# A change to a kernel

A Trainium2 kernel in Tile. Each change is traced through the code before it is run; then its result is given, and at the end why.

## The inputs

From the reference program:

~~~python
kernel_name = 'mk_cond_seq_d2_seqx_r2_c563f6'
~~~

The reference program's inputs, by name, type and shape:

~~~text
x: float32 [8, 512, 512]
cond_2048: float32 [8, 1024]
mask_BxSx1_fk1: float32 [8, 512, 1]
mask_BxS_ff1: float32 [8, 512]
L0_cond_ln_w: float32 [512]
L0_cond_ln_b: float32 [512]
L0_cond_Wq: float32 [512, 512]
L0_cond_bq: float32 [512]
L0_cond_Wk: float32 [512, 512]
L0_cond_bk: float32 [512]
L0_cond_Wv: float32 [512, 512]
L0_cond_bv: float32 [512]
L0_cond_W_emb: float32 [1024, 1024]
L0_cond_b_emb: float32 [1024]
L0_cond_ln2_w: float32 [512]
L0_cond_ln2_b: float32 [512]
L0_cond_W_out: float32 [512, 512]
L0_cond_b_out: float32 [512]
L1_cond_norm_w: float32 [512]
L1_cond_norm_b: float32 [512]
L1_cond_q_w: float32 [512, 512]
L1_cond_q_b: float32 [512]
L1_cond_k_w: float32 [512, 512]
L1_cond_k_b: float32 [512]
L1_cond_v_w: float32 [512, 512]
L1_cond_v_b: float32 [512]
L1_cond_emb_w: float32 [1024, 1024]
L1_cond_emb_b: float32 [1024]
L1_cond_sb_norm_w: float32 [512]
L1_cond_sb_norm_b: float32 [512]
L1_cond_out_w: float32 [512, 512]
L1_cond_out_b: float32 [512]
~~~

## The kernel

This version passes the check below.

~~~python
from contextlib import ExitStack
from itertools import chain, islice
import concourse.bass as bass
import concourse.tile as tile
from concourse import mybir
from concourse.masks import make_identity
from concourse._compat import with_exitstack
F32 = mybir.dt.float32
F32R = mybir.dt.float32r
AF = mybir.ActivationFunctionType
ALU = mybir.AluOpType
AX = mybir.AxisListType
B, S, D, TE = 8, 512, 512, 1024
P = 128
NC = S // P
ND = D // P
EPS = 1e-5
MASK = 1.0e6
MM = 216
TR = 107
COL = {}
_n = 0
for _l in ("L0", "L1"):
    for _k, _w in (("ln_w", 4), ("ln_b", 4), ("ln2_w", 4), ("ln2_b", 4), ("b_emb", 8)):
        COL[_l, _k] = _n
        _n += _w
for _l in ("L0", "L1"):
    COL[_l, "mask"] = _n
    _n += 32
@with_exitstack
def kernel_body(ctx: ExitStack, tc: tile.TileContext, x, cond, mask0, mask1, w0, w1, out):
    nc = tc.nc
    layers = {"L0": w0, "L1": w1}
    masks = {"L0": mask0, "L1": mask1}
    const = ctx.enter_context(tc.tile_pool(name="const", bufs=1))
    wp = ctx.enter_context(tc.tile_pool(name="wp", bufs=1))
    sb = ctx.enter_context(tc.tile_pool(name="sb", bufs=2))
    sm = ctx.enter_context(tc.tile_pool(name="sm", bufs=2))
    ps = ctx.enter_context(tc.tile_pool(name="ps", bufs=2, space=bass.MemoryType.PSUM))
    dr = ctx.enter_context(tc.tile_pool(name="dr", bufs=1, space=bass.MemoryType.DRAM))
    BUFS = {"xc": 4, "xT": 16, "v": 6, "A": 12, "hl": 2, "yT": 4, "y": 3, "aux": 1, "stk": 4}
    BANKS = {"mm": 2, "S": 2, "ST": 2, "a": 1, "d": 1}
    def big(tag, name, dtype=F32, shape=(P, 512)):
        return sb.tile(list(shape), dtype, name=name, tag=tag, bufs=BUFS[tag])
    def bank(tag, name, parts=P):
        return ps.tile([parts, 512], F32, name=name, tag=tag, bufs=BANKS[tag])
    def mm_bank(name):
        return bank("mm", name)
    def chunk(i):
        return slice(i * P, (i + 1) * P)
    full = slice(0, 512)
    ident = const.tile([P, P], F32, name="ident")
    make_identity(nc, ident)
    mhalf = const.tile([P, NC], F32, name="mhalf")
    nc.gpsimd.memset(mhalf, -0.5)
    rows = big("y", "rows", shape=(P, P))
    nc.vector.memset(rows, 0.0)
    for l in ("L0", "L1"):
        for k, n in (("ln_w", 4), ("ln_b", 4), ("ln2_w", 4), ("ln2_b", 4), ("b_emb", 8)):
            r = COL[l, k]
            nc.scalar.dma_start(rows[r : r + n, :], layers[l][k].rearrange("(r c) -> r c", c=P))
        r = COL[l, "mask"]
        nc.scalar.dma_start(rows[r : r + 32, :], masks[l].rearrange("b (c p) -> (b c) p", p=P))
    cps = mm_bank("cps")
    nc.tensor.transpose(cps[:, :P], rows, ident)
    cols = const.tile([P, P], F32, name="cols")
    nc.vector.tensor_copy(cols, cps[:, :P])
    def col(l, k, i):
        c = COL[l, k] + i
        return cols[:, c : c + 1]
    sel = const.tile([P, 2, P], F32R, name="sel")
    nc.gpsimd.memset(sel.bitcast(F32), 0.0)
    nc.gpsimd.memset(sel[0:2, 0].bitcast(F32), 1.0)
    nc.gpsimd.memset(sel[64:66, 1].bitcast(F32), 1.0)
    selq, selv = sel[:, 0, :], sel[:, 1, :]
    sel8 = const.tile([P, 8], F32, name="sel8")
    nc.vector.tensor_reduce(
        sel8, ident.rearrange("p (c b) -> p b c", c=4)[:, 0:8, :], AX.X, ALU.add
    )
    eg = const.tile([P, 4, 32], F32, name="eg")
    nc.gpsimd.memset(eg, 0.0)
    for g in range(4):
        nc.gpsimd.memset(eg[:, g, g : g + 1], 1.0)
    mbd = {}
    for l in ("L0", "L1"):
        mrow = big("y", f"mrow{l}", shape=(B, 512))
        nc.scalar.dma_start(mrow, masks[l])
        nc.vector.tensor_scalar(mrow, mrow, -1.0, MASK, ALU.add, ALU.mult)
        mhl = big("hl", f"mhl{l}", F32R, (B, 2, 512))
        nc.vector.tensor_copy(mhl[:, 0, :], mrow)
        nc.vector.tensor_tensor(mhl[:, 1, :], mrow, mhl[:, 0, :].bitcast(F32), ALU.subtract)
        mbd[l] = dr.tile([B, 2, 512], F32, name=f"mbd{l}")
        nc.scalar.dma_start(mbd[l], mhl.bitcast(F32))
    W = {"L0": {}, "L1": {}}
    def load_w(l, k):
        raw = big("stk", f"raw{l}{k}", shape=(P, ND, 512))
        nc.sync.dma_start(raw, layers[l][k].rearrange("(j p) e -> p j e", p=P))
        W[l]["raw" + k] = raw
    def split_w(l, k):
        raw = W[l]["raw" + k]
        W[l][k] = ([], [])
        for j in range(ND):
            hi = wp.tile([P, 512], F32R, name=f"{l}{k}h{j}", tag=f"{k}h{j}")
            lo = wp.tile([P, 512], F32R, name=f"{l}{k}l{j}", tag=f"{k}l{j}")
            if k == "Wo":
                nc.scalar.copy(hi, raw[:, j, :])
                nc.vector.tensor_tensor(lo, raw[:, j, :], hi.bitcast(F32), ALU.subtract)
            else:
                sc = col(l, "ln_w", j)
                nc.scalar.activation(hi, raw[:, j, :], AF.Copy, scale=sc)
                nc.vector.scalar_tensor_tensor(
                    lo, raw[:, j, :], sc, hi.bitcast(F32), ALU.mult, ALU.subtract
                )
            W[l][k][0].append(hi)
            W[l][k][1].append(lo)
    def prep_bias(l):
        w = layers[l]
        lnb32 = big("y", f"lnb32{l}", shape=(P, ND, 32))
        nc.gpsimd.memset(lnb32, 0.0)
        for j in range(ND):
            nc.gpsimd.tensor_copy(lnb32[:, j, 0:1], col(l, "ln_b", j))
        bf = big("y", f"bf{l}", shape=(96, 512))
        nc.gpsimd.memset(bf, 0.0)
        for i, k in enumerate(("bq", "bk", "bv")):
            nc.gpsimd.dma_start(bf[32 * i : 32 * i + 1, :], w[k].unsqueeze(0))
        bps = bank("a", f"bps{l}", 96)
        for i, k in ((1, "Wk"), (2, "Wv"), (0, "Wq")):
            for j in range(ND):
                nc.tensor.matmul(
                    bps[32 * i : 32 * i + 32, :],
                    lnb32[:, j, :],
                    W[l]["raw" + k][:, j, :],
                    start=(j == 0),
                    stop=(j == ND - 1),
                )
        nc.vector.tensor_tensor(bf, bps, bf, ALU.add)
        if l == "L1":
            bt = bank("S", "bt")
            for g in range(4):
                nc.tensor.transpose(bt[:, 96 * g : 96 * g + 96], bf[:, chunk(g)], ident[:96, :96])
            bc = const.tile([P, 4, 2], F32, name="bcol")
            nc.vector.tensor_copy(
                bc, bt[:, 0:384].rearrange("p (g c e) -> p g c e", g=4, c=3)[:, :, 0:2, 0]
            )
            W[l]["bcol"] = bc
        W[l]["bf"] = bf
    def prep_bias_rows(l):
        bf = W[l].pop("bf")
        bhl = const.tile([P, 512], F32R, name=f"bhl{l}", tag="bhl")
        nc.gpsimd.memset(bhl.bitcast(F32), 0.0)
        nc.vector.tensor_copy(bhl[0:96], bf)
        nc.gpsimd.memset(bhl[96:98].bitcast(F32), 1.0)
        blo = big("y", f"blo{l}", F32R, (96, 512))
        nc.vector.tensor_tensor(blo, bf, bhl[0:96].bitcast(F32), ALU.subtract)
        for i in range(3):
            nc.gpsimd.dma_start(
                bhl[32 * i + 1 : 32 * i + 2].bitcast(F32), blo[32 * i : 32 * i + 1].bitcast(F32)
            )
        W[l]["bhl"] = bhl
    def load_bo(l):
        bo = const.tile([P, 512], F32, name=f"bo{l}", tag="bo")
        nc.sync.dma_start(bo, layers[l]["bo"].partition_broadcast(P))
        W[l]["bo"] = bo
    silT = const.tile([P, 8, 32], F32, name="silT")
    def prep_cond():
        cs = big("hl", "cs", shape=(B, TE))
        nc.scalar.dma_start(cs, cond)
        nc.scalar.activation(cs, cs, AF.Silu)
        cp = mm_bank("cp")
        for kb in range(8):
            nc.tensor.transpose(cp[:, 8 * kb : 8 * kb + 8], cs[:, chunk(kb)], ident[:8, :8])
        nc.gpsimd.memset(silT, 0.0)
        nc.vector.tensor_copy(silT[:, :, 0:8], cp[:, 0:64].rearrange("p (k b) -> p k b", k=8))
    def prep_emb(l):
        ssb = []
        for h in range(2):
            ep = mm_bank(f"ep{l}{h}")
            for t in range(2):
                raw = big("stk", f"we{l}{h}{t}", shape=(P, 4, 512))
                nc.sync.dma_start(
                    raw,
                    layers[l]["W_emb"][512 * t : 512 * t + 512, 512 * h : 512 * h + 512].rearrange(
                        "(k p) e -> p k e", p=P
                    ),
                )
                for cg in range(4):
                    nc.tensor.matmul(
                        ep[32 * cg : 32 * cg + 32, :], silT[:, 4 * t + cg, :], raw[:, cg, :],
                        start=(t == 0), stop=(t == 1),
                    )
            ev = big("y", f"ev{l}{h}")
            nc.vector.tensor_copy(ev, ep)
            sp = mm_bank(f"sp{l}{h}")
            for j in range(ND):
                nc.tensor.matmul(sp[:, 8 * j : 8 * j + 8], ev[:, chunk(j)], sel8, start=True, stop=True)
            t = const.tile([P, ND, 8], F32, name=f"emb{l}{h}")
            for j in range(ND):
                nc.vector.tensor_scalar(
                    t[:, j, :], sp[:, 8 * j : 8 * j + 8], col(l, "b_emb", 4 * h + j), None, ALU.add
                )
            ssb.append(t)
        sc = const.tile([P, ND, 8], F32, name=f"sc{l}")
        sh = const.tile([P, ND, 8], F32, name=f"sh{l}")
        nc.vector.tensor_scalar(ssb[0], ssb[0], 1.0, None, ALU.add)
        for j in range(ND):
            nc.vector.tensor_scalar(sc[:, j, :], ssb[0][:, j, :], col(l, "ln2_w", j), None, ALU.mult)
            nc.vector.scalar_tensor_tensor(
                sh[:, j, :], ssb[0][:, j, :], col(l, "ln2_b", j), ssb[1][:, j, :], ALU.mult, ALU.add
            )
        W[l]["sc"], W[l]["sh"] = sc, sh
    def normalize(srcs, tag):
        s = tag[0]
        mv = sm.tile([P, NC, 2], F32, name=f"mv{tag}", tag="mv" + s)
        for c in range(NC):
            st = sm.tile([P, 6], F32, name=f"st{tag}{c}", tag="st" + s)
            nc.vector.bn_stats(st, srcs[c])
            nc.vector.bn_aggr(mv[:, c, :], st)
        ve = sm.tile([P, NC], F32, name=f"ve{tag}", tag="ve" + s)
        nc.gpsimd.tensor_scalar(ve, mv[:, :, 1], 1.0, EPS, ALU.mult, ALU.add)
        rstd = sm.tile([P, NC], F32, name=f"rs{tag}", tag="rs" + s)
        nc.gpsimd.tensor_tensor(rstd, ve, mhalf, ALU.pow)
        nm = sm.tile([P, NC], F32, name=f"nm{tag}", tag="nm" + s)
        nc.gpsimd.tensor_scalar(nm, mv[:, :, 0], -1.0, 0.0, ALU.mult, ALU.add)
        for c in range(NC):
            nc.gpsimd.tensor_scalar(
                srcs[c], srcs[c], nm[:, c : c + 1], rstd[:, c : c + 1], ALU.add, ALU.mult
            )
    st = {}
    def load_x(l, b, src):
        xs = []
        for c in range(NC):
            xt = big("xc", f"x{l}{b}{c}")
            nc.sync.dma_start(xt, src[chunk(c), :])
            xs.append(xt)
        normalize(xs, f"f{l}{b}")
        st[l, "xs", b] = xs
    def run(gen):
        for _ in gen:
            pass
    def mix(a, b, na, nb):
        a, b = iter(a), iter(b)
        live = [True, True]
        while any(live):
            for i, (g, n) in enumerate(((a, na), (b, nb))):
                for _ in range(n):
                    c = next(g, None)
                    if c is None:
                        live[i] = False
                        break
                    yield c
    def transpose_x(l, b, tag="mm"):
        xs = st.pop((l, "xs", b))
        hi, lo = [], []
        for j in range(ND):
            tp = bank(tag, f"xp{l}{b}{j}")
            for c in range(NC):
                nc.tensor.transpose(tp[:, chunk(c)], xs[c][:, chunk(j)], ident)
                yield TR
            h = big("xT", f"xh{l}{b}{j}", F32R)
            o = big("xT", f"xl{l}{b}{j}", F32R)
            nc.scalar.copy(h, tp)
            nc.vector.tensor_tensor(o, tp, h.bitcast(F32), ALU.subtract)
            hi.append(h)
            lo.append(o)
        st[l, "xT", b] = (hi, lo)
    def project(pt, left, right, lsl, rsl, extra=None):
        n = 3 * ND + (extra is not None)
        i = 0
        for a, r in ((0, 0), (0, 1), (1, 0)):
            for j in range(ND):
                nc.tensor.matmul(
                    pt, left[a][j][:, lsl], right[r][j][:, rsl], start=(i == 0), stop=(i == n - 1)
                )
                i += 1
                yield MM
        if extra is not None:
            nc.tensor.matmul(pt, extra[0], extra[1], start=False, stop=True)
            yield MM
    def values(l, b):
        vs = []
        for c in range(NC):
            vp = mm_bank(f"vp{l}{b}{c}")
            yield from project(vp, st[l, "xT", b], W[l]["Wv"], chunk(c), full, (selv, W[l]["bhl"]))
            t = big("v", f"v{l}{b}{c}")
            nc.scalar.activation(t, vp, AF.Copy, scale=col(l, "mask", 4 * b + c))
            vs.append(t)
        st[l, "v", b] = vs
    def hidden(l, b, tag="mm"):
        ys = st.pop((l, "ys", b))
        sc, sh = W[l]["sc"], W[l]["sh"]
        hh, hl = [], []
        for j in range(ND):
            tp = bank(tag, f"hp{l}{b}{j}")
            for c in range(NC):
                nc.tensor.transpose(tp[:, chunk(c)], ys[c][:, chunk(j)], ident)
                yield TR
            h = big("xT", f"hh{l}{b}{j}", F32R)
            o = big("xT", f"hl{l}{b}{j}", F32R)
            f = big("y", f"sl{l}{b}{j}")
            nc.scalar.activation(f, tp, AF.Silu, bias=sh[:, j, b : b + 1], scale=sc[:, j, b : b + 1])
            nc.vector.tensor_copy(h, f)
            nc.vector.tensor_tensor(o, f, h.bitcast(F32), ALU.subtract)
            hh.append(h)
            hl.append(o)
        st[l, "h", b] = (hh, hl)
    def output(l, b, res, dst):
        h = st.pop((l, "h", b))
        for c in range(NC):
            xr = big("y", f"xr{l}{b}{c}")
            nc.sync.dma_start(xr, res[chunk(c), :])
            nc.gpsimd.tensor_tensor(xr, xr, W[l]["bo"], ALU.add)
            op = mm_bank(f"op{l}{b}{c}")
            yield from project(op, h, W[l]["Wo"], chunk(c), full)
            nc.vector.tensor_tensor(xr, xr, op, ALU.add)
            nc.sync.dma_start(dst[chunk(c), :], xr)
    x1 = [dr.tile([S, D], F32, name=f"x1_{b}") for b in range(B)]
    def l0_k(b):
        kr = big("hl", f"kr{b}", F32R)
        nc.gpsimd.memset(kr.bitcast(F32), 0.0)
        nc.gpsimd.memset(kr[32:34].bitcast(F32), 1.0)
        nc.gpsimd.dma_start(kr[96:98].bitcast(F32), mbd["L0"][b])
        ks = sm.tile([P, 4], F32, name=f"ks{b}", tag="ks")
        ke = []
        for i in range(4):
            kp = mm_bank(f"kp{b}{i}")
            yield from project(kp, W["L0"]["Wk"], st["L0", "xT", b], chunk(i), full, (W["L0"]["bhl"][:, chunk(i)], kr))
            nm = sm.tile([P, 1], F32, name=f"km{b}{i}", tag="km")
            nc.vector.tensor_reduce(nm, kp, AX.X, ALU.max, negate=True)
            t = big("A", f"ke{b}{i}")
            nc.scalar.activation(t, kp, AF.Exp, bias=nm, accum_out=ks[:, i : i + 1])
            ke.append(t)
        rk = sm.tile([P, 4], F32, name=f"rk{b}", tag="rk")
        nc.vector.reciprocal(rk, ks)
        st["ke", b], st["rk", b] = ke, rk
    def l0_kn(b):
        ke = st.pop(("ke", b))
        kn = []
        for c in range(NC):
            tp = bank("S", f"kt{b}{c}")
            for i in range(4):
                nc.tensor.transpose(tp[:, chunk(i)], ke[i][:, chunk(c)], ident)
                yield TR
            t = big("A", f"kn{b}{c}")
            nc.scalar.copy(t, tp)
            kn.append(t)
        st["kn", b] = kn
    def l0_att(b):
        kn, vs, rk = st.pop(("kn", b)), st.pop(("L0", "v", b)), st.pop(("rk", b))
        at = bank("a", f"at{b}")
        for i in range(4):
            for c in range(NC):
                for u in range(2):
                    h = slice(P * i + 64 * u, P * i + 64 * u + 64)
                    nc.tensor.matmul(
                        at[64 * u : 64 * u + 64, 64 * i : 64 * i + 64],
                        kn[c][:, h],
                        vs[c][:, h],
                        start=(c == 0),
                        stop=(c == NC - 1),
                    )
        ab = big("hl", f"ab{b}", shape=(P, 4, 130))
        nc.gpsimd.memset(ab, 0.0)
        nc.gpsimd.memset(ab[0:64, :, 128:129], 1.0)
        nc.gpsimd.memset(ab[64:128, :, 129:130], 1.0)
        at4 = at[:, 0:256].rearrange("p (i e) -> p i e", i=4)
        for u in range(2):
            r = slice(64 * u, 64 * u + 64)
            nc.vector.tensor_tensor(
                ab[r, :, r], at4[r], rk[r].unsqueeze(2).broadcast_to([64, 4, 64]), ALU.mult
            )
        st["ab", b] = ab
    def l0_q(b):
        qe = []
        for c in range(NC):
            qp = mm_bank(f"qp{b}{c}")
            yield from project(qp, st["L0", "xT", b], W["L0"]["Wq"], chunk(c), full, (selq, W["L0"]["bhl"]))
            q3 = qp.rearrange("p (h d) -> p h d", h=8)
            qm = sm.tile([P, 8], F32, name=f"qm{b}{c}", tag="qm")
            nc.vector.tensor_reduce(qm, q3, AX.X, ALU.max)
            t = big("A", f"qe{b}{c}")
            nc.vector.tensor_tensor(
                t.rearrange("p (h d) -> p h d", h=8), q3, qm.unsqueeze(2).broadcast_to([P, 8, 64]), ALU.subtract
            )
            nc.scalar.activation(t, t, AF.Exp)
            qe.append(t)
        st["qe", b] = qe
    def l0_y(b):
        qe, ab = st.pop(("qe", b)), st.pop(("ab", b))
        qt = []
        for i in range(4):
            tp = bank("S", f"qt{b}{i}")
            for c in range(NC):
                nc.tensor.transpose(tp[:, chunk(c)], qe[c][:, chunk(i)], ident)
                yield TR
            t = big("yT", f"qT{b}{i}")
            nc.scalar.copy(t, tp)
            qt.append(t)
        ys = []
        for c in range(NC):
            y = big("xT", f"yL0{b}{c}")
            for hf in range(2):
                yp = bank("ST", f"yp{b}{c}{hf}")
                for u in range(2):
                    i = 2 * hf + u
                    nc.tensor.matmul(
                        yp[:, 130 * u : 130 * u + 130], qt[i][:, chunk(c)], ab[:, i, :], start=True, stop=True
                    )
                    yield MM
                y3 = yp[:, 0:260].rearrange("p (u e) -> p u e", u=2)
                rd = sm.tile([P, 2, 2], F32, name=f"rd{b}{c}{hf}", tag="rd")
                nc.vector.reciprocal(rd, y3[:, :, 128:130])
                nc.vector.tensor_tensor(
                    y[:, 256 * hf : 256 * hf + 256].rearrange("p (u h d) -> p u h d", u=2, h=2),
                    y3[:, :, 0:128].rearrange("p u (h d) -> p u h d", h=2),
                    rd.unsqueeze(3).broadcast_to([P, 2, 2, 64]),
                    ALU.mult,
                )
            ys.append(y)
        normalize(ys, f"bL0{b}")
        st["L0", "ys", b] = ys
    qst, kst = [], []
    def l1_init():
        for i in range(2):
            q = big("stk", f"qst{i}", F32R, (106, 4, 512))
            k = big("stk", f"kst{i}", F32R, (106, 4, 512))
            nc.gpsimd.memset(q[96:98].bitcast(F32), 1.0)
            qst.append(q)
            kst.append(k)
        kc = const.tile([8, 4], F32, name="kc")
        nc.vector.tensor_reduce(kc, ident[0:8, 0:8].rearrange("p (j t) -> p j t", t=2), AX.X, ALU.add)
        for j in range(4):
            t = big("y", f"kc{j}", F32R, (8, 512))
            nc.vector.tensor_copy(t, kc[:, j : j + 1].broadcast_to([8, 512]))
            for i in range(2):
                nc.sync.dma_start(kst[i][98:106, j, :].bitcast(F32), t.bitcast(F32))
    def l1_qk(G):
        b, g = divmod(G, 4)
        for k, bi in (("Wk", 1), ("Wq", 0)):
            pp = mm_bank(f"pp{k}{G}")
            yield from project(pp, W["L1"][k], st["L1", "xT", b], chunk(g), full)
            hl = big("hl", f"hl{k}{G}", F32R, (P, 2, 512))
            bias = W["L1"]["bcol"][:, g, bi : bi + 1]
            nc.scalar.activation(hl[:, 0, :], pp, AF.Identity, bias=bias)
            nc.vector.scalar_tensor_tensor(
                hl[:, 1, :], pp, bias, hl[:, 0, :].bitcast(F32), ALU.add, ALU.subtract
            )
            n = 98 if k == "Wk" else 96
            d = dr.tile([n, 4, 512], F32, name=f"d{k}{G}", tag=f"d{k}", bufs=8)
            order = (0, 1, 0) if k == "Wq" else (0, 0, 1)
            for i, o in enumerate(order):
                nc.sync.dma_start(
                    d[32 * i : 32 * i + 32].rearrange("p j n -> j p n"), hl[:, o, :].bitcast(F32)
                )
            if k == "Wk":
                nc.sync.dma_start(d[96:98], mbd["L1"][b].unsqueeze(1).broadcast_to([2, 4, 512]))
            st["d", k, G] = d
    def l1_stack(G):
        nc.sync.dma_start(kst[G % 2][0:98].bitcast(F32), st.pop(("d", "Wk", G)))
        nc.sync.dma_start(qst[G % 2][0:96].bitcast(F32), st.pop(("d", "Wq", G)))
    def l1_max(G):
        q, k = qst[G % 2], kst[G % 2]
        nm = sm.tile([P, NC, 4], F32, name=f"nm{G}", tag="nm4")
        for c in range(NC):
            for j in range(4):
                sp = bank("S", f"s{G}{c}{j}")
                nc.tensor.matmul(sp, q[0:98, j, chunk(c)], k[0:98, j, :], start=True, stop=True)
                nc.vector.tensor_reduce(nm[:, c, j : j + 1], sp, AX.X, ALU.max, negate=True)
                yield
        mi = sm.tile([P, NC, 4, 2], F32R, name=f"mi{G}", tag="mi")
        nc.vector.tensor_copy(mi[:, :, :, 0], nm)
        nc.vector.tensor_tensor(mi[:, :, :, 1], nm, mi[:, :, :, 0].bitcast(F32), ALU.subtract)
        mp = bank("S", f"mp{G}", 32)
        nc.tensor.transpose(mp[:, :P], mi.bitcast(F32).rearrange("p c j t -> p (c j t)"), ident)
        aux = big("aux", f"aux{G}", F32R, (32, P))
        nc.scalar.copy(aux, mp[:, :P])
        for c in range(NC):
            nc.sync.dma_start(
                q[98:106, :, chunk(c)].bitcast(F32),
                aux[8 * c : 8 * c + 8].bitcast(F32).unsqueeze(1).broadcast_to([8, 4, P]),
            )
    def l1_att(G):
        b, g = divmod(G, 4)
        q, k = qst[G % 2], kst[G % 2]
        if g == 0:
            st["den", b] = bank("d", f"den{b}")
            st["yT", b] = []
        st["yp", G] = bank("a", f"yT{G}")
        st["acc", G] = []
        for m in range(NC):
            cur = []
            for j in range(4):
                sp = bank("ST", f"t{G}{m}{j}")
                nc.tensor.matmul(sp, k[:, j, chunk(m)], q[:, j, :], start=True, stop=True)
                e = big("A", f"e{G}{m}{j}")
                nc.scalar.activation(e, sp, AF.Exp)
                cur.append(e)
                if j == 1 and m > 0:
                    l1_av(G, m - 1)
                yield
            st["e", G, m] = cur
    def l1_av(G, m):
        b, g = divmod(G, 4)
        es, yp = st.pop(("e", G, m)), st["yp", G]
        for j in range(4):
            h = 4 * g + j
            nc.tensor.matmul(
                yp[32 * j : 32 * j + 32, :],
                st["L1", "v", b][m][:, 32 * h : 32 * h + 32],
                es[j],
                start=(m == 0),
                stop=(m == NC - 1),
            )
        acc = st["acc", G]
        if m == 0:
            acc.extend(es)
        else:
            for j in range(4):
                eng = nc.vector if m == NC - 1 or (m == NC - 2 and j < 2) else nc.gpsimd
                eng.tensor_tensor(acc[j], acc[j], es[j], ALU.add)
        if m == NC - 1:
            t = big("yT", f"yTs{G}")
            nc.vector.tensor_copy(t, st.pop(("yp", G)))
            st["yT", b].append(t)
    def l1_den(G):
        b, g = divmod(G, 4)
        den = st["den", b]
        acc = st.pop(("acc", G))
        for j in range(4):
            nc.tensor.matmul(
                den[32 * j : 32 * j + 32, :], eg[:, g, :], acc[j], start=(g == 0), stop=(g == 3)
            )
    def l1_y(b):
        dn = big("y", f"dn{b}")
        nc.scalar.copy(dn, st.pop(("den", b)))
        dp = mm_bank(f"dp{b}")
        for c in range(NC):
            nc.tensor.transpose(dp[:, chunk(c)], dn[:, chunk(c)], ident)
            yield TR
        rd = sm.tile([P, NC, 4, 4], F32, name=f"rdd{b}", tag="rdd")
        d4 = dp.rearrange("p (c j r) -> p c j r", c=4, j=4)
        for c in range(NC):
            nc.vector.reciprocal(rd[:, c].rearrange("p g j -> p j g"), d4[:, c, :, 0:4])
        yT = st.pop(("yT", b))
        ys = []
        for c in range(NC):
            tp = mm_bank(f"yt{b}{c}")
            for g in range(4):
                nc.tensor.transpose(tp[:, chunk(g)], yT[g][:, chunk(c)], ident)
                yield TR
            y = big("xT", f"yL1{b}{c}")
            nc.vector.tensor_tensor(
                y.rearrange("p (h d) -> p h d", h=16),
                tp.rearrange("p (h d) -> p h d", h=16),
                rd[:, c].rearrange("p g j -> p (g j)").unsqueeze(2).broadcast_to([P, 16, 32]),
                ALU.mult,
            )
            ys.append(y)
        normalize(ys, f"bL1{b}")
        st["L1", "ys", b] = ys
    load_x("L0", 0, x[0])
    for k in ("Wk", "Wv", "Wq", "Wo"):
        load_w("L0", k)
    split_w("L0", "Wk")
    run(transpose_x("L0", 0, "S"))
    prep_bias("L0")
    prep_bias_rows("L0")
    split_w("L0", "Wv")
    split_w("L0", "Wq")
    for b in range(B + 1):
        last = b == B
        if last:
            first, second = chain(l1_qk(0), l1_qk(1)), chain(l1_qk(2), l1_qk(3))
        else:
            first, second = l0_k(b), values("L0", b)
        if b == 0:
            run(first)
            prep_cond()
            prep_emb("L0")
            split_w("L0", "Wo")
            load_bo("L0")
            run(second)
            run(l0_kn(b))
        else:
            run(mix(l0_y(b - 1), first, 4, 6))
            run(islice(second, 26 if not last else 24))
            run(mix(hidden("L0", b - 1, "S"), second, 4, 7))
            tail = output("L0", b - 1, x[b - 1], x1[b - 1])
            run(mix(l0_kn(b) if not last else values("L1", 0), tail, 4 if not last else 13, 12))
        if b + 1 < B:
            load_x("L0", b + 1, x[b + 1])
        elif not last:
            load_x("L1", 0, x1[0])
        if last:
            break
        l0_att(b)
        if b == B - 2:
            for k in ("Wk", "Wv", "Wq", "Wo"):
                load_w("L1", k)
        if b == B - 1:
            split_w("L1", "Wk")
            prep_bias("L1")
            split_w("L1", "Wv")
        nxt = transpose_x("L1", 0, "S") if b == B - 1 else transpose_x("L0", b + 1, "S")
        run(mix(nxt, l0_q(b), 4, 13))
        if b == B - 1:
            split_w("L1", "Wq")
            prep_bias_rows("L1")
        if b == 1:
            prep_emb("L1")
    split_w("L1", "Wo")
    load_bo("L1")
    l1_init()
    l1_stack(0)
    l1_stack(1)
    run(l1_max(0))
    load_x("L1", 1, x1[1])
    run(transpose_x("L1", 1))
    def filler(b):
        n = b + 1
        if n == B:
            l1_den(4 * b - 1)
            yield from l1_y(b - 1)
            yield from hidden("L1", b - 1)
            yield from output("L1", b - 1, x1[b - 1], out[b - 1])
            return
        yield from l1_qk(4 * n)
        if b > 0:
            l1_den(4 * b - 1)
            yield from mix(l1_y(b - 1), l1_qk(4 * n + 1), 4, 5)
            yield from l1_qk(4 * n + 2)
            yield from mix(hidden("L1", b - 1), l1_qk(4 * n + 3), 4, 6)
            yield from output("L1", b - 1, x1[b - 1], out[b - 1])
        else:
            for g in range(1, 4):
                yield from l1_qk(4 * n + g)
        if n + 1 < B:
            yield from mix(transpose_x("L1", n + 1), values("L1", n), 4, 13)
        else:
            yield from values("L1", n)
    NG = 4 * B
    LEAD = 3
    for b in range(B):
        n = b + 1
        if n + 1 < B:
            load_x("L1", n + 1, x1[n + 1])
        fill = filler(b)
        pre = 0.3 if n < B else 0.0
        total = (1.0 * (b > 0) * (20 * TR + 16 * TR + 48 * MM) + (n < B) * (16 * TR + 148 * MM)) / 4
        for g in range(4):
            G = 4 * b + g
            state = [0.0]
            def pump(cost):
                state[0] += cost
                while state[0] > 0:
                    c = next(fill, None)
                    if c is None:
                        break
                    state[0] -= c
            if G > 0:
                l1_av(G - 1, NC - 1)
            pump(pre * total)
            mx = l1_max(G + 1) if G + 1 < NG else iter(())
            for i, _ in enumerate(l1_att(G)):
                if i >= LEAD:
                    next(mx, None)
                    if i % 4 == 3:
                        next(mx, None)
                if i == 5 and g > 0:
                    l1_den(G - 1)
                pump((1 - pre) * total / 16)
            run(mx)
            if G + 2 < NG:
                l1_stack(G + 2)
        run(fill)
    l1_av(NG - 1, NC - 1)
    l1_den(NG - 1)
    run(l1_y(B - 1))
    run(hidden("L1", B - 1))
    run(output("L1", B - 1, x1[B - 1], out[B - 1]))
_L0 = (("ln_w", "ln_w"), ("ln_b", "ln_b"), ("Wq", "Wq"), ("bq", "bq"), ("Wk", "Wk"), ("bk", "bk"),
       ("Wv", "Wv"), ("bv", "bv"), ("W_emb", "W_emb"), ("b_emb", "b_emb"), ("ln2_w", "ln2_w"),
       ("ln2_b", "ln2_b"), ("Wo", "W_out"), ("bo", "b_out"))
_L1 = (("ln_w", "norm_w"), ("ln_b", "norm_b"), ("Wq", "q_w"), ("bq", "q_b"), ("Wk", "k_w"), ("bk", "k_b"),
       ("Wv", "v_w"), ("bv", "v_b"), ("W_emb", "emb_w"), ("b_emb", "emb_b"), ("ln2_w", "sb_norm_w"),
       ("ln2_b", "sb_norm_b"), ("Wo", "out_w"), ("bo", "out_b"))
def kernel(**inputs):
    import numpy as _np
    import concourse.bacc as _bacc
    import concourse.tile as _tile
    from concourse import mybir as _mybir
    from concourse.bass_utils import run_bass_kernel_spmd as _run
    nc = _bacc.Bacc("TRN2", target_bir_lowering=False, num_devices=1)
    arrays = {}
    def arg(name, shape=None):
        a = _np.ascontiguousarray(inputs[name])
        if shape is not None:
            a = a.reshape(shape)
        arrays[f"in_{name}"] = a
        return nc.dram_tensor(f"in_{name}", a.shape, _mybir.dt.from_np(a.dtype), kind="ExternalInput").ap()
    x = arg("x")
    cond = arg("cond_2048")
    m0 = arg("mask_BxSx1_fk1", (B, S))
    m1 = arg("mask_BxS_ff1")
    w0 = {k: arg("L0_cond_" + n) for k, n in _L0}
    w1 = {k: arg("L1_cond_" + n) for k, n in _L1}
    out = nc.dram_tensor("out_0", (B, S, D), F32, kind="ExternalOutput").ap()
    with _tile.TileContext(nc) as tc:
        kernel_body(tc, x, cond, m0, m1, w0, w1, out)
    r = _run(nc, [arrays], core_ids=[0])
    return r.results[0]["out_0"]
~~~

## The check

Each version is built for the chip and then run in the instruction-level simulator with its race detector on. The run must end, and the outputs must be finite and agree with the reference within bounds. A version can fail by a data race, a semaphore race, a deadlock, NaN or inf, wrong values, a read of memory that it has not written, or a refusal by the build. The simulator fills memory that was never written with NaN and refuses most reads of bytes that still belong to an earlier tile. Tile gives a tile its slot at its first write; tiles of one tag take their slots in the order in which the code first writes them, while other ready work may be reordered; a deadlock over slots is found when the kernel is built. The race detector takes semaphore waits and drains, with what follows from them, as order. Queue order serves between TensorE's matmuls and transposes, except in the row-tile case below; on another engine it does not order a compute instruction's write after an earlier compute instruction's read, whatever the distance. It also counts as data races, when nothing orders them, two engines on one PSUM bank and 32-partition quadrant, reads included; two matmuls from different row tiles of one tiling mode into one bank and quadrant; and two Pool instructions in which different Q7 cores both read or both write the same 16 partitions, the cores being counted from each operand's start partition. A wait on an engine's compute instruction covers its earlier compute instructions. Most reads of SBUF or PSUM bytes last written under another tensor's name are refused, padding included.

## Change 1, to the kernel above

~~~diff
--- before.py
+++ after.py
@@ -20,13 +20,11 @@
 TR = 107
 COL = {}
 _n = 0
+VECS = (("ln_w", 4), ("ln_b", 4), ("ln2_w", 4), ("ln2_b", 4), ("b_emb", 8))
 for _l in ("L0", "L1"):
-    for _k, _w in (("ln_w", 4), ("ln_b", 4), ("ln2_w", 4), ("ln2_b", 4), ("b_emb", 8)):
+    for _k, _w in VECS + (("mask", 32),):
         COL[_l, _k] = _n
         _n += _w
-for _l in ("L0", "L1"):
-    COL[_l, "mask"] = _n
-    _n += 32
 @with_exitstack
 def kernel_body(ctx: ExitStack, tc: tile.TileContext, x, cond, mask0, mask1, w0, w1, out):
     nc = tc.nc
@@ -53,18 +51,17 @@
     make_identity(nc, ident)
     mhalf = const.tile([P, NC], F32, name="mhalf")
     nc.gpsimd.memset(mhalf, -0.5)
-    rows = big("y", "rows", shape=(P, P))
-    nc.vector.memset(rows, 0.0)
-    for l in ("L0", "L1"):
-        for k, n in (("ln_w", 4), ("ln_b", 4), ("ln2_w", 4), ("ln2_b", 4), ("b_emb", 8)):
-            r = COL[l, k]
-            nc.scalar.dma_start(rows[r : r + n, :], layers[l][k].rearrange("(r c) -> r c", c=P))
-        r = COL[l, "mask"]
-        nc.scalar.dma_start(rows[r : r + 32, :], masks[l].rearrange("b (c p) -> (b c) p", p=P))
-    cps = mm_bank("cps")
-    nc.tensor.transpose(cps[:, :P], rows, ident)
-    cols = const.tile([P, P], F32, name="cols")
-    nc.vector.tensor_copy(cols, cps[:, :P])
+    cols = const.tile([P, 112], F32, name="cols")
+    def prep_cols(l, queues):
+        rows = big("y", f"rows{l}", shape=(56, P))
+        base = COL[l, "ln_w"]
+        for i, (k, n) in enumerate(VECS):
+            r = COL[l, k] - base
+            queues[i % 2].dma_start(rows[r : r + n, :], layers[l][k].rearrange("(r c) -> r c", c=P))
+        queues[1].dma_start(rows[24:56, :], masks[l].rearrange("b (c p) -> (b c) p", p=P))
+        cps = mm_bank(f"cps{l}")
+        nc.tensor.transpose(cps[:, :56], rows, ident[:56, :56])
+        nc.vector.tensor_copy(cols[:, base : base + 56], cps[:, :56])
     def col(l, k, i):
         c = COL[l, k] + i
         return cols[:, c : c + 1]
@@ -82,7 +79,7 @@
     for g in range(4):
         nc.gpsimd.memset(eg[:, g, g : g + 1], 1.0)
     mbd = {}
-    for l in ("L0", "L1"):
+    def prep_mask(l):
         mrow = big("y", f"mrow{l}", shape=(B, 512))
         nc.scalar.dma_start(mrow, masks[l])
         nc.vector.tensor_scalar(mrow, mrow, -1.0, MASK, ALU.add, ALU.mult)
@@ -113,7 +110,8 @@
                 )
             W[l][k][0].append(hi)
             W[l][k][1].append(lo)
-    def prep_bias(l):
+    ROW = {"Wq": 0, "Wk": 32, "Wv": 64}
+    def bias_begin(l):
         w = layers[l]
         lnb32 = big("y", f"lnb32{l}", shape=(P, ND, 32))
         nc.gpsimd.memset(lnb32, 0.0)
@@ -121,42 +119,41 @@
             nc.gpsimd.tensor_copy(lnb32[:, j, 0:1], col(l, "ln_b", j))
         bf = big("y", f"bf{l}", shape=(96, 512))
         nc.gpsimd.memset(bf, 0.0)
-        for i, k in enumerate(("bq", "bk", "bv")):
-            nc.gpsimd.dma_start(bf[32 * i : 32 * i + 1, :], w[k].unsqueeze(0))
-        bps = bank("a", f"bps{l}", 96)
-        for i, k in ((1, "Wk"), (2, "Wv"), (0, "Wq")):
-            for j in range(ND):
-                nc.tensor.matmul(
-                    bps[32 * i : 32 * i + 32, :],
-                    lnb32[:, j, :],
-                    W[l]["raw" + k][:, j, :],
-                    start=(j == 0),
-                    stop=(j == ND - 1),
-                )
-        nc.vector.tensor_tensor(bf, bps, bf, ALU.add)
-        if l == "L1":
-            bt = bank("S", "bt")
-            for g in range(4):
-                nc.tensor.transpose(bt[:, 96 * g : 96 * g + 96], bf[:, chunk(g)], ident[:96, :96])
-            bc = const.tile([P, 4, 2], F32, name="bcol")
-            nc.vector.tensor_copy(
-                bc, bt[:, 0:384].rearrange("p (g c e) -> p g c e", g=4, c=3)[:, :, 0:2, 0]
-            )
-            W[l]["bcol"] = bc
-        W[l]["bf"] = bf
-    def prep_bias_rows(l):
-        bf = W[l].pop("bf")
+        for k, r in ROW.items():
+            nc.scalar.dma_start(bf[r : r + 1, :], w["b" + k[1]].unsqueeze(0))
+        W[l]["lnb32"], W[l]["bf"], W[l]["bps"] = lnb32, bf, bank("a", f"bps{l}", 96)
+    def bias_fold(l, k):
+        r = slice(ROW[k], ROW[k] + 32)
+        bps, bf = W[l]["bps"], W[l]["bf"]
+        for j in range(ND):
+            nc.tensor.matmul(
+                bps[r, :], W[l]["lnb32"][:, j, :], W[l]["raw" + k][:, j, :], start=(j == 0), stop=(j == ND - 1)
+            )
+        nc.vector.tensor_tensor(bf[r], bps[r], bf[r], ALU.add)
+    def bias_rows_begin(l):
         bhl = const.tile([P, 512], F32R, name=f"bhl{l}", tag="bhl")
         nc.gpsimd.memset(bhl.bitcast(F32), 0.0)
-        nc.vector.tensor_copy(bhl[0:96], bf)
         nc.gpsimd.memset(bhl[96:98].bitcast(F32), 1.0)
-        blo = big("y", f"blo{l}", F32R, (96, 512))
-        nc.vector.tensor_tensor(blo, bf, bhl[0:96].bitcast(F32), ALU.subtract)
-        for i in range(3):
-            nc.gpsimd.dma_start(
-                bhl[32 * i + 1 : 32 * i + 2].bitcast(F32), blo[32 * i : 32 * i + 1].bitcast(F32)
-            )
         W[l]["bhl"] = bhl
+        W[l]["blo"] = big("y", f"blo{l}", F32R, (96, 512))
+    def bias_rows(l, k):
+        r = slice(ROW[k], ROW[k] + 32)
+        bf, bhl, blo = W[l]["bf"], W[l]["bhl"], W[l]["blo"]
+        nc.vector.tensor_copy(bhl[r], bf[r])
+        nc.vector.tensor_tensor(blo[r], bf[r], bhl[r].bitcast(F32), ALU.subtract)
+        nc.scalar.dma_start(
+            bhl[ROW[k] + 1 : ROW[k] + 2].bitcast(F32), blo[ROW[k] : ROW[k] + 1].bitcast(F32)
+        )
+    def bias_cols(l):
+        bt = bank("S", "bt")
+        bf = W[l]["bf"]
+        for g in range(4):
+            nc.tensor.transpose(bt[:, 96 * g : 96 * g + 96], bf[:, chunk(g)], ident[:96, :96])
+        bc = const.tile([P, 4, 2], F32, name="bcol")
+        nc.vector.tensor_copy(
+            bc, bt[:, 0:384].rearrange("p (g c e) -> p g c e", g=4, c=3)[:, :, 0:2, 0]
+        )
+        W[l]["bcol"] = bc
     def load_bo(l):
         bo = const.tile([P, 512], F32, name=f"bo{l}", tag="bo")
         nc.sync.dma_start(bo, layers[l]["bo"].partition_broadcast(P))
@@ -208,7 +205,7 @@
                 sh[:, j, :], ssb[0][:, j, :], col(l, "ln2_b", j), ssb[1][:, j, :], ALU.mult, ALU.add
             )
         W[l]["sc"], W[l]["sh"] = sc, sh
-    def normalize(srcs, tag):
+    def normalize(srcs, tag, dve=False):
         s = tag[0]
         mv = sm.tile([P, NC, 2], F32, name=f"mv{tag}", tag="mv" + s)
         for c in range(NC):
@@ -219,20 +216,26 @@
         nc.gpsimd.tensor_scalar(ve, mv[:, :, 1], 1.0, EPS, ALU.mult, ALU.add)
         rstd = sm.tile([P, NC], F32, name=f"rs{tag}", tag="rs" + s)
         nc.gpsimd.tensor_tensor(rstd, ve, mhalf, ALU.pow)
-        nm = sm.tile([P, NC], F32, name=f"nm{tag}", tag="nm" + s)
-        nc.gpsimd.tensor_scalar(nm, mv[:, :, 0], -1.0, 0.0, ALU.mult, ALU.add)
-        for c in range(NC):
+        if not dve:
+            nm = sm.tile([P, NC], F32, name=f"nm{tag}", tag="nm" + s)
+            nc.gpsimd.tensor_scalar(nm, mv[:, :, 0], -1.0, 0.0, ALU.mult, ALU.add)
+        for c in range(NC):
+            if dve:
+                nc.vector.tensor_scalar(
+                    srcs[c], srcs[c], mv[:, c, 0:1], rstd[:, c : c + 1], ALU.subtract, ALU.mult
+                )
+                continue
             nc.gpsimd.tensor_scalar(
                 srcs[c], srcs[c], nm[:, c : c + 1], rstd[:, c : c + 1], ALU.add, ALU.mult
             )
     st = {}
-    def load_x(l, b, src):
+    def load_x(l, b, src, dve=False):
         xs = []
         for c in range(NC):
             xt = big("xc", f"x{l}{b}{c}")
             nc.sync.dma_start(xt, src[chunk(c), :])
             xs.append(xt)
-        normalize(xs, f"f{l}{b}")
+        normalize(xs, f"f{l}{b}", dve)
         st[l, "xs", b] = xs
     def run(gen):
         for _ in gen:
@@ -419,20 +422,18 @@
         normalize(ys, f"bL0{b}")
         st["L0", "ys", b] = ys
     qst, kst = [], []
-    def l1_init():
-        for i in range(2):
-            q = big("stk", f"qst{i}", F32R, (106, 4, 512))
-            k = big("stk", f"kst{i}", F32R, (106, 4, 512))
-            nc.gpsimd.memset(q[96:98].bitcast(F32), 1.0)
-            qst.append(q)
-            kst.append(k)
-        kc = const.tile([8, 4], F32, name="kc")
-        nc.vector.tensor_reduce(kc, ident[0:8, 0:8].rearrange("p (j t) -> p j t", t=2), AX.X, ALU.add)
+    kc = const.tile([8, 4], F32, name="kc")
+    nc.vector.tensor_reduce(kc, ident[0:8, 0:8].rearrange("p (j t) -> p j t", t=2), AX.X, ALU.add)
+    def l1_init(i):
+        q = big("stk", f"qst{i}", F32R, (106, 4, 512))
+        k = big("stk", f"kst{i}", F32R, (106, 4, 512))
+        nc.gpsimd.memset(q[96:98].bitcast(F32), 1.0)
         for j in range(4):
-            t = big("y", f"kc{j}", F32R, (8, 512))
+            t = big("y", f"kc{i}{j}", F32R, (8, 512))
             nc.vector.tensor_copy(t, kc[:, j : j + 1].broadcast_to([8, 512]))
-            for i in range(2):
-                nc.sync.dma_start(kst[i][98:106, j, :].bitcast(F32), t.bitcast(F32))
+            nc.sync.dma_start(k[98:106, j, :].bitcast(F32), t.bitcast(F32))
+        qst.append(q)
+        kst.append(k)
     def l1_qk(G):
         b, g = divmod(G, 4)
         for k, bi in (("Wk", 1), ("Wq", 0)):
@@ -557,15 +558,24 @@
             ys.append(y)
         normalize(ys, f"bL1{b}")
         st["L1", "ys", b] = ys
-    load_x("L0", 0, x[0])
-    for k in ("Wk", "Wv", "Wq", "Wo"):
+    prep_cols("L0", (nc.sync, nc.scalar))
+    load_x("L0", 0, x[0], dve=True)
+    load_w("L0", "Wk")
+    bias_begin("L0")
+    prep_mask("L0")
+    prep_cond()
+    for k in ("Wv", "Wq", "Wo"):
         load_w("L0", k)
     split_w("L0", "Wk")
+    bias_rows_begin("L0")
+    bias_fold("L0", "Wk")
+    bias_rows("L0", "Wk")
     run(transpose_x("L0", 0, "S"))
-    prep_bias("L0")
-    prep_bias_rows("L0")
-    split_w("L0", "Wv")
-    split_w("L0", "Wq")
+    load_x("L0", 1, x[1])
+    for k in ("Wv", "Wq"):
+        split_w("L0", k)
+        bias_fold("L0", k)
+        bias_rows("L0", k)
     for b in range(B + 1):
         last = b == B
         if last:
@@ -574,47 +584,58 @@
             first, second = l0_k(b), values("L0", b)
         if b == 0:
             run(first)
-            prep_cond()
-            prep_emb("L0")
+            run(second)
+            run(l0_kn(b))
             split_w("L0", "Wo")
             load_bo("L0")
-            run(second)
-            run(l0_kn(b))
         else:
             run(mix(l0_y(b - 1), first, 4, 6))
+            if last:
+                l1_init(0)
+                l1_stack(0)
             run(islice(second, 26 if not last else 24))
             run(mix(hidden("L0", b - 1, "S"), second, 4, 7))
             tail = output("L0", b - 1, x[b - 1], x1[b - 1])
-            run(mix(l0_kn(b) if not last else values("L1", 0), tail, 4 if not last else 13, 12))
-        if b + 1 < B:
-            load_x("L0", b + 1, x[b + 1])
-        elif not last:
-            load_x("L1", 0, x1[0])
+            if not last:
+                run(mix(l0_kn(b), tail, 4, 12))
+            else:
+                load_x("L1", 1, x1[1])
+                tail = mix(values("L1", 0), tail, 13, 12)
+                run(mix(l1_max(0), mix(transpose_x("L1", 1), tail, 4, 25), 1, 6))
         if last:
             break
+        if b == B - 1:
+            load_x("L1", 0, x1[0])
+        elif b > 0:
+            load_x("L0", b + 1, x[b + 1])
         l0_att(b)
+        if b == 0:
+            prep_emb("L0")
         if b == B - 2:
             for k in ("Wk", "Wv", "Wq", "Wo"):
                 load_w("L1", k)
         if b == B - 1:
+            bias_begin("L1")
             split_w("L1", "Wk")
-            prep_bias("L1")
+            bias_fold("L1", "Wk")
             split_w("L1", "Wv")
+            bias_fold("L1", "Wv")
+            bias_fold("L1", "Wq")
+            bias_cols("L1")
         nxt = transpose_x("L1", 0, "S") if b == B - 1 else transpose_x("L0", b + 1, "S")
         run(mix(nxt, l0_q(b), 4, 13))
         if b == B - 1:
             split_w("L1", "Wq")
-            prep_bias_rows("L1")
+            bias_rows_begin("L1")
+            bias_rows("L1", "Wv")
         if b == 1:
+            prep_cols("L1", (nc.sync, nc.sync))
+            prep_mask("L1")
             prep_emb("L1")
     split_w("L1", "Wo")
     load_bo("L1")
-    l1_init()
-    l1_stack(0)
+    l1_init(1)
     l1_stack(1)
-    run(l1_max(0))
-    load_x("L1", 1, x1[1])
-    run(transpose_x("L1", 1))
     def filler(b):
         n = b + 1
         if n == B:
~~~

### Trace

1. The hunks in order.
 - COL is repacked: L0 takes 0..55 and L1 takes 56..111. `cols` becomes [P,112].
 - `prep_cols` uses a 56-row `y` tile and an `mm` bank.
 - `prep_mask` becomes a function (tags `y`, `hl`).
 - The bias work is split into `bias_begin`, `bias_fold`, `bias_rows_begin`, `bias_rows` and `bias_cols` (tag `y`, banks `a` and `S`, `bhl`).
 - `normalize` gains a `dve` path.
 - `l1_init(i)` makes one stack pair (`stk`, `y`).
 - The prologue is reordered, and `load_x("L0", 1)` moves ahead of the loop.
 - At `last`, `l1_init(0)`, `l1_stack(0)`, `load_x("L1", 1)`, `l1_max(0)` and `transpose_x("L1", 1)` move into the iteration. The last one uses tags `mm` and `xT`.

2. Columns. The widths 4+4+4+4+8 make 24, so the L0 mask sits at 24..55, the L1 vectors at 56..79 and the L1 mask at 80..111. In `rows`, r runs over 0..23 and the mask fills 24..55, so all 56 rows are written. The transpose gives [128,56] with `ident[:56, :56]`. L1 columns are first read in `prep_emb("L1")` at b=1, just after `prep_cols("L1")`. Sound.

3. Does tag `y` (3 slots) jam in the prologue? The order is rowsL0, lnb32L0, bfL0, mrowL0, bloL0. mrow takes the slot of rows after its transpose, and blo takes mrow's slot after `mhl`. lnb32, bf and blo stay live until the Wq fold and rows; no other `y` tile is written before that. `transpose_x` and `split_w` use none. Closed. For L1 at b=7 only lnb32 and bf are live during `l0_q`, then blo.

4. Bias pieces. `bias_fold` writes bps quadrant 1, then 2, then 0, each with its own start, and VectorE reads the same quadrant that was just finished. Both inputs start in that quadrant. `bf` is memset before its row DMAs. For L1 only the Wv rows of `bhl` are filled; `selv` picks rows 64 and 65, and the other rows come from the full memset. `blo[64:65]` is read after `blo[r]` with r=64..95. `bcol` takes q and k from bf after all three folds. Values agree.

5. `dve=True`: (x − mean)·rstd with two fp32 [P,1] scalars, all in SBUF. It equals the Pool form up to rounding, and both scalars share a dtype as the Trainium skill's page on DVE scalar operands asks.

6. Stacks. `stk` has 4 slots: raw L1 Wk, Wv, Wq, Wo from b=6. Wk, Wv and Wq are folded and split by the end of b=7, so qst0 and kst0 find slots while raw Wo stays. After `split_w("L1", "Wo")`, qst1 and kst1 fit. `k[98:106]` comes from the kc tiles, `q[96:98]` from the memset, and 0:98 / 0:96 from `l1_stack(0)`, whose `d` tiles `l1_qk(0)` made. Closed.

7. `mix(l1_max(0), …, 1, 6)`: `l1_max` yields None, which `mix` takes as the end. Is it cut off? `live[0]` goes False at once, but every round still calls `next` on it. The inner stream yields 16 (transposes) + 52 (values, 4×13) + 48 (output, 4×12) = 116. At 6 per round that is 19 full rounds and a twentieth with 2. `l1_max` needs 17 calls, so it finishes, the aux DMAs included. This works by a margin of three rounds.

8. What is live in tag `xT` (16 slots) when that mix begins? xT of L1 batch 0 has 8 tiles (xh, xl for j=0..3), written at b=7. All of them are read by `values("L1", 0)` up to chunk c=3. `hidden("L0", 7)` wrote 8 more (hh, hl), read by `output("L0", 7)` up to c=3. The yL07 tiles were released after hidden's transposes; hidden's last four tiles took their slots. So 8 + 8 = 16 and no slot is free.

9. `transpose_x("L1", 1)` now runs inside the same mix: `mix(transpose_x("L1", 1), tail, 4, 25)` with `tail = mix(values("L1", 0), tail, 13, 12)`. Its tiles `xh`, `xl` need `xT` slots through `nc.scalar.copy(h, tp)` and the subtract. The first slot can come only when values c=3 or output c=3 has run its matmuls.

10. Banks of tag `mm` (2). By hand, round 1: 4 transposes write xpL110 (bank 0), 13 matmuls write vpL100 (bank 1), then 12 matmuls write opL070. That one waits for a bank. xpL110 is not released, since its copy waits for an `xT` slot. vpL100's activation is ready (`v` has 6 slots, and batch 7's four were released after `l0_att(7)`), so bank 1 passes to opL070. Its add into xr releases it again. Round 2: xpL111 is first written, ahead of vpL101, and takes bank 1. Next comes vpL101, which needs a bank.

11. Can either bank come free? Bank 0 holds xpL110 and bank 1 holds xpL111; both wait on copies into `xT` tiles. Those wait for values chunk 3 or output chunk 3. Values chunk 1 itself needs the bank, and output chunk 1 comes behind it in the tag. Could the scheduler move vpL101 ahead of xpL111? Tiles of one tag are first written in code order, so no. Could the other tag users help? `l1_max(0)` uses `S` only and frees neither `mm` nor `xT`. The cycle is closed: xT slot → values/output c=3 → mm bank → the copy → xT slot.

12. Did the version before have this? There `run(transpose_x("L1", 1))` came after values and output had ended, with all 16 slots of xT released as far as needed. In `filler`, output of b−1 ends before `mix(transpose_x(n + 1), values(n), 4, 13)`, so 8 slots are free. Only the moved call meets a full tag.

13. Remaining places. `load_x("L1", 1)` uses `xc`, free after batch 0's transposes at b=7. b=0 skips its load because x[1] is already loaded, and later trips load b+1. Nothing else jams earlier.

14. Weighing. The slot cycle of steps 8 to 11 does not depend on timing and is met while the kernel is built, before any race or value could show. The forecast is a deadlock over `xT` and `mm` slots in the last iteration.

Verdict before the run: it deadlocks (chance of passing: 4 in 100).

### Result

The version deadlocked.

~~~text
DeadlockException: Deadlock detected!
Tile L1Woh0_5499 (needed by I-5501, InstTensorCopy from kernel.py::103) is waiting for a slot of tag 'Woh0' of pool 'wp' (bufs=1); all of that tag's slots are held by L0Woh0_498.
Tile L1Woh1_5503 (needed by I-5505, InstTensorCopy from kernel.py::103) is waiting for a slot of tag 'Woh1' of pool 'wp' (bufs=1); all of that tag's slots are held by L0Woh1_502.
Tile L1Woh2_5507 (needed by I-5509, InstTensorCopy from kernel.py::103) is waiting for a slot of tag 'Woh2' of pool 'wp' (bufs=1); all of that tag's slots are held by L0Woh2_506.
Tile L1Woh3_5511 (needed by I-5513, InstTensorCopy from kernel.py::103) is waiting for a slot of tag 'Woh3' of pool 'wp' (bufs=1); all of that tag's slots are held by L0Woh3_510.
Tile xL120_5534 (needed by I-5535, InstDMACopy from kernel.py::236) is waiting for a slot of tag 'xc' of pool 'sb' (bufs=4); all of that tag's slots are held by xL110_5236, xL111_5238, xL112_5240, xL113_5242.
Tile xhL110_5318 (needed by I-5320, InstTensorCopy from kernel.py::264) is waiting for a slot of tag 'xT' of pool 'sb' (bufs=16); all of that tag's slots are held by hhL070_5164, hhL071_5191, hhL072_5209, hhL073_5230, hlL070_5165, hlL071_5192, hlL072_5210, hlL073_5231, xhL100_4792, xhL101_4820, xhL102_4848, xhL103_4876, xlL100_4793, xlL101_4821, xlL102_4849, xlL103_4877.
Tile kst1_5518 (needed by I-5532, InstDMACopy from kernel.py::459) is waiting for a slot of tag 'stk' of pool 'sb' (bufs=4); all of that tag's slots are held by kst0_5094, qst0_5093, qst1_5517, rawL1Wo_4133.
Tile vpL101_5332 (needed by I-5333, InstMatmult from kernel.py::274) is waiting for a slot of tag 'mm' of pool 'ps' (bufs=2); all of that tag's slots are held by xpL110_5271, xpL111_5322.
Tile kc10_5520 (needed by I-5521, InstTensorCopy from kernel.py::433) is waiting for a slot of tag 'y' of pool 'sb' (bufs=3); all of that tag's slots are held by xrL071_5354, xrL072_5412, xrL073_5475.
[cut]
~~~

## Trying a fix

Steps 8 to 11 found this. xhL110 waits for `xT`, whose 16 slots hold hh, hl of L07 and xh, xl of L10; vpL101 waits for `mm`, held by xpL110 and xpL111. `transpose_x("L1", 1)` must follow the mix of values and output.

~~~diff
--- before.py
+++ after.py
@@ -602,5 +602,6 @@
                 load_x("L1", 1, x1[1])
                 tail = mix(values("L1", 0), tail, 13, 12)
-                run(mix(l1_max(0), mix(transpose_x("L1", 1), tail, 4, 25), 1, 6))
+                run(mix(l1_max(0), tail, 1, 5))
+                run(transpose_x("L1", 1))
         if last:
             break
~~~

Values and output now finish on both `mm` banks before the transposes need `xT` slots, so the cycle is gone. The tail yields 52 + 48 = 100; at 5 a round `l1_max(0)` gets 21 calls and needs 17, where 6 would give exactly 17. The early load keeps its 4 `xc` slots until the transposes, and the next load comes later. The remaining risk is a race or wrong value that the build failure hid in the reordered prologue or split bias rows. Chance of passing: 85 in 100.

The patched version passed the check.

The run confirms that the cycle is gone and that the regrouped prologue and bias code pass the check; the patched version was not run on a chip. The patch cures the fault and gives up the interleaving of the transposes with values and output. "must follow the mix" is too strong: following values' last chunk frees eight slots. The place after `l1_stack(1)` would serve too. No run tested the 5 alone.

## Why change 1 failed

Tile gives a slot at a tile's first write, and tiles of one tag are first written in code order; both come from the check's text. So a tile that cannot be copied out keeps its bank from the readers behind it. Before the change, `run(transpose_x("L1", 1))` stood after both readers in the code, and that order protected it.

On a chip. The build stops while the instructions are being ordered, so no program exists and nothing reaches a chip.

The trace in hindsight. Steps 8 to 11 decided it and hold. The yields and calls of step 7 recount correctly.

Step 3 is false, harmlessly, in "only lnb32 and bf are live during `l0_q`": `bias_fold("L1", "Wq")`, the last reader of lnb32, stands before `l0_q`, so in code order only bf stays live. Step 4 is false in "the other rows come from the full memset": `bhl[96:98]` is set to 1.0 afterwards; `selv` picks neither row.

The deadlock settles the slot doubt only. Races and values of the regrouped bias and column code are covered by the pass of the patched version.

To carry over. When a generator is moved into a mix with the readers that hold its destination tag, count the live destination slots, then list the first writes of the shared PSUM tag in code order; tiles that cannot be evacuated before those readers have run must not take every bank that the readers still need.
